# A change to a kernel

A Trainium2 kernel in raw Bass. Each change is traced through the code before it is run; then its result is given, and at the end why.

## The inputs

From the reference program:

~~~python
kernel_name = 'mk_dlrm_tower_d1_rec_r8_31a26a'
~~~

The reference program's inputs, by name, type and shape:

~~~text
r_dense: float32 [2048, 128]
ids: int32 [2048, 26]
tbl_0: float32 [12500, 128]
tbl_1: float32 [12500, 128]
tbl_2: float32 [1000, 128]
tbl_3: float32 [1250, 128]
tbl_4: float32 [12500, 128]
tbl_5: float32 [12500, 128]
tbl_6: float32 [1000, 128]
tbl_7: float32 [1000, 128]
tbl_8: float32 [1250, 128]
tbl_9: float32 [12500, 128]
tbl_10: float32 [1000, 128]
tbl_11: float32 [125000, 128]
tbl_12: float32 [12500, 128]
tbl_13: float32 [12500, 128]
tbl_14: float32 [1250, 128]
tbl_15: float32 [12500, 128]
tbl_16: float32 [1000, 128]
tbl_17: float32 [12500, 128]
tbl_18: float32 [1250, 128]
tbl_19: float32 [1000, 128]
tbl_20: float32 [1000, 128]
tbl_21: float32 [1000, 128]
tbl_22: float32 [1000, 128]
tbl_23: float32 [1000, 128]
tbl_24: float32 [1000, 128]
tbl_25: float32 [1000, 128]
W_top1: float32 [479, 512]
b_top1: float32 [512]
W_top2: float32 [512, 256]
b_top2: float32 [256]
W_top3: float32 [256, 1]
~~~

## The kernel

This version passes the check below. Parts that the changes do not touch are left out, as marked.

~~~python
from contextlib import ExitStack
import concourse.bass as bass
from concourse import mybir
F32 = mybir.dt.float32
F32R = mybir.dt.float32r
F16 = mybir.dt.float16
I32 = mybir.dt.int32
U32 = mybir.dt.uint32
ALU = mybir.AluOpType
ACT = mybir.ActivationFunctionType
P = 128
ONEHOT = 10
RING = 4
MAX_ROUND = 4
BLOCKS = 4
def plan(table_rows):
# ... lines 17 to 19 left out
    first = ONEHOT - 7
    onehot = sorted(small[-7:] + small[:first])
# ... lines 22 to 30 left out
def pair_weight_pieces(nv, half, per_chunk):
# ... lines 32 to 36 left out
    for n in range(half):
        pieces.append((triu(n, nv - half + n), 1, (nv - 1) // per_chunk, (nv - 1) % per_chunk * half + n, 1))
        m = nv - half + n
        while m < nv - 1:
            cnt = min(nv - 1 - m, per_chunk - m % per_chunk)
            pieces.append((triu(n, m + 1), cnt, m // per_chunk, m % per_chunk * half + n + nv - m - 1, half - 1))
            m += cnt
    return pieces
def dlrm_tower(nc, r_dense, ids, tables, W1, b1, W2, b2, W3, out):
    B, NT = ids.shape
    D = r_dense.shape[1]
    F1, F2 = W1.shape[1], W2.shape[1]
    NV = NT + 1
    HALF = (NV - 1) // 2
    PAIRS = NV * HALF
    TILES = B // P
    UNITS = TILES // 2
    END = UNITS - 1
    Q = 2 * P
    NJ, NI = 4, P // 4
    F1C, F2C = F1 // P, F2 // P
    PC = -(-PAIRS // P)
# ... lines 59 to 66 stand in the diff
    onehot, rounds = plan([t.shape[0] for t in tables])
    NR = len(rounds)
    flat = [n for r in rounds for n in r]
    place = {n: i for i, n in enumerate(flat)}
    dense_round = [r for r in range(NR) if 0 in rounds[r]][0]
    V = tables[onehot[0]].shape[0]
    CH = 8
    VP = V // CH
    VP16 = VP // 16 * 16
    assert VP * CH == V and VP <= P and V <= 2048 and D == P and F1C == 4 and F2C == 2 and K % 2 == 0
    assert NV % 2 == 1 and MC * PC == NV and KP <= P and 18 * NV <= 500 and dense_round == NR - 1
    w1_pieces = pair_weight_pieces(NV, HALF, MC)
    STORED = 16 * NJ
    SHUFFLED = 16 * (PC + 1)
# ... lines 81 to 87 stand in the diff
        def psum(name, shape, dt):
            return ctx.enter_context(nc.psum_tensor(name, shape, dt))
        def sem(name):
            return ctx.enter_context(nc.semaphore(name))
        T = sb("T", [P, 3, P, NV], F32)
        tab_hi = sb("tab_hi", [P, K, CH, D], F32R)
        tab_lo = sb("tab_lo", [P, K, CH, D], F32R)
        hot = sb("hot", [P, 2, CH, Q], F32R)
        rows = sb("rows", [P, 2, len(flat), D], F32)
        gram = sb("gram", [P, 2, NV, Q // NJ], F32)
        pairs = sb("pairs", [P, 2, PC, Q], F32)
        dense = sb("dense", [P, 2, Q], F32)
        w1 = sb("w1", [P, PC + 1, F1], F32)
        w2 = sb("w2", [P, F1C, F2], F32)
        w3 = sb("w3", [P, F2], F32)
        bias1 = sb("bias1", [P, F1C], F32)
        bias2 = sb("bias2", [P, F2], F32)
        h1 = sb("h1", [P, F1C, Q], F32)
# ... lines 106 to 112 stand in the diff
        ids_hot = spare[:, 2 * CH * D:2 * CH * D + K * (TILES - 1) + P]
        ident_half = spare[0:K, 5 * CH * D // 2:5 * CH * D // 2 + P * K // 2].bitcast(F16).rearrange("p (k o) -> p k o", k=K)
        ids_t = rows[:, 1, IDS_PLACE:].rearrange("p n d -> p (n d)").bitcast(F16)[0:K, 0:B]
        def table_at(region, first):
            return region[:, first:first + CH * D].rearrange("p (c d) -> p c d", c=CH)
        gram_flat = gram[:].rearrange("p s n q -> p (s n q)")
        raw_slots = [table_at(spare, i * CH * D) for i in range(2)] + [table_at(gram_flat, i * CH * D) for i in range(3)]
        whole_raw = [table_at(w1[:].rearrange("p c f -> p (c f)"), 0), table_at(pairs[:].rearrange("p a c q -> p (a c q)"), 0),
                     table_at(h1[:].rearrange("p f q -> p (f q)"), 0)]
        in_turn = [k for k in range(K) if k not in WHOLE]
        raw = [whole_raw[WHOLE.index(k)] if k in WHOLE else raw_slots[in_turn.index(k) % len(raw_slots)] for k in range(K)]
        look_ps = psum("look_ps", [P, RING, 512], F32)
        gram_ps = psum("gram_ps", [P, 2, 512], F32)
        mlp_ps = psum("mlp_ps", [P, 2, 2, Q], F32)
        steps = gram_ps[:, 1, 500:500 + CH]
        ids_first_landed = sem("ids_first_landed")
        ids_landed = sem("ids_landed")
# ... lines 130 to 136 stand in the diff
        shuffled = [sem(f"shuffled{i}") for i in range(2)]
        dots_last_stored = [sem(f"dots_last_stored{l}") for l in range(2)]
        shuffled_last = [[sem(f"shuffled_last{l}_{c}") for c in range(PC)] for l in range(2)]
        stored = sem("stored")
        ident_zero = sem("ident_zero")
# ... lines 142 to 147 stand in the diff
        ids_turned = sem("ids_turned")
        ids_t_ready = sem("ids_t_ready")
        ids_spread = sem("ids_spread")
        ids_relative = sem("ids_relative")
        hi_ready = sem("hi_ready")
        lo_ready = sem("lo_ready")
        hot_ready = sem("hot_ready")
        hot_looked = sem("hot_looked")
        turned = sem("turned")
        look_free = sem("look_free")
        dense_ready = sem("dense_ready")
        steps_ready = sem("steps_ready")
        gram_done = sem("gram_done")
        gram_free = sem("gram_free")
        l1_done = sem("l1_done")
        h1_ready = sem("h1_ready")
        l2_done = sem("l2_done")
        biased = sem("biased")
        y_ready = sem("y_ready")
# ... lines 167 to 169 left out
            return 1 + u % 2
        def T_tile(u, l):
            return T[:, l * second(u)]
# ... lines 173 to 209 stand in the diff
            return [mlp_ps[:, 1].rearrange("p f q -> p (f q)"), gram_ps[:, 0], gram_ps[:, 1],
                    mlp_ps[:, 0].rearrange("p f q -> p (f q)"), look_ps[:, 3]][j]
        def ids_bank(g):
# ... lines 213 to 216 left out
        def last_l1(l, f):
            if l == 0:
                return look_ps[:, f // 2, f % 2 * P:(f % 2 + 1) * P]
            return [mlp_ps[:, 0, 0], mlp_ps[:, 1, 0], gram_ps[:, 0], gram_ps[:, 1]][f][:, 0:P]
        def last_l2(l):
            return look_ps[:, 2 + l, 0:F2]
        def dots_store(rows_dram, j, first, end):
            at = 64 * (j // 2) + NV * (j % 2)
            return (rows_dram.rearrange("m n (j i) -> m n j i", j=NJ)[:, :, j],
                    gram[at:at + NV, j % 2, :, first:end])
        def pairs_load(rows_dram, c, dst):
            samples, step = rows_dram.shape[2], NV + 1
            count = min(MC, NV - 1 - MC * c)
            src = rows_dram.rearrange("m n s -> (m n s)")[(MC * c * step + 1) * samples:
                                                          ((MC * c + count) * step + 1) * samples]
            src = src.rearrange("(m x) -> m x", m=count)[:, 0:HALF * samples]
            return dst[0:count * HALF], src.rearrange("m (k s) -> m k s", k=HALF)
        def far_load(rows_dram, dst):
            first, step = (NV - HALF) * NV, NV + 1
            return (dst[KP - HALF:KP],
                    rows_dram.rearrange("m n s -> (m n) s")[first:first + (HALF - 1) * step + 1:step])
        def pieces(u, l):
            ends = [9, 18, 27, NI] if u == END and l == 1 else [6, 14, 23, NI]
            return list(zip([0] + ends, ends))
# ... lines 241 to 244 left out
        def _(sp):
            def load_raw(k):
                if k not in WHOLE and in_turn.index(k) >= len(raw_slots):
                    sp.wait_ge(lo_ready, in_turn.index(k) - len(raw_slots) + 1)
                src = tables[onehot[k]].rearrange("(p c) d -> p c d", c=CH)
                sp.dma_start(raw[k][0:VP16], src[0:VP16]).then_inc(raw_landed[k], 16)
                sp.dma_start(raw[k][VP16:VP], src[VP16:VP]).then_inc(raw_landed[k], 16)
            def load_dense(u, l):
                t = 2 * u + l
# ... lines 254 to 264 stand in the diff
                        sp.dma_start(w1[r:r + step * (cnt - 1) + 1:step, c, :], W1[w_row:w_row + cnt, :]
                                     ).then_inc(weights_landed, 16)
            def load_small_weights():
                sp.dma_start(w1[:, PC, :], W1[PAIRS:PAIRS + D, :]).then_inc(weights_landed, 16)
                with nc.allow_non_contiguous_dma(reason="a few hundred words"):
                    sp.dma_start(bias1[:], b1.rearrange("(c p) -> p c", p=P)).then_inc(weights_landed, 16)
                sp.dma_start(w3[:], W3.rearrange("f o -> o f").to_broadcast([P, F2])).then_inc(weights_landed, 16)
                sp.dma_start(bias2[:], b2.rearrange("(o f) -> o f", o=1).to_broadcast([P, F2])).then_inc(weights_landed, 16)
            def shuffle(u):
                if u >= 2:
                    sp.wait_ge(shuffled[u % 2], SHUFFLED * (u // 2))
# ... lines 276 to 281 stand in the diff
                for c in range(PC):
                    sp.dma_start(*pairs_load(dots[u % 2], c, pairs[0:KP, u % 2, c])).then_inc(shuffled[u % 2], 16)
                sp.dma_start(*far_load(dots[u % 2], pairs[0:KP, u % 2, PC - 1])).then_inc(shuffled[u % 2], 16)
            def shuffle_last(l, groups, chunks):
                sp.wait_ge(gram_free, BLOCKS * (2 * END + l + 1))
                for j in groups:
                    sp.dma_start(*dots_store(dots_last[l], j, l * NI, (l + 1) * NI)).then_inc(dots_last_stored[l], 16)
                if l == 0:
                    sp.wait_ge(l1_done, 2 * (END - 1))
                sp.wait_ge(dots_last_stored[l], STORED)
                for c in chunks:
                    sp.dma_start(*pairs_load(dots_last[l], c, last_pairs(l, c))).then_inc(shuffled_last[l][c], 16)
                if l == 0:
                    sp.dma_start(*far_load(dots_last[l], last_pairs(l, PC - 1))).then_inc(shuffled_last[l][PC - 1], 16)
            sp.dma_start(ids_first[:], ids_v[:, 0, :]).then_inc(ids_first_landed, 16)
            sp.dma_start(ids_all[:], ids_v).then_inc(ids_landed, 16)
            for k in range(8):
                load_raw(k)
# ... lines 300 to 324 stand in the diff
            shuffle_last(1, range(NJ // 2), range(0, PC, 2))
            sp.wait_ge(y_ready, 2 * UNITS)
            sp.dma_start(out.rearrange("(p t) o -> p (t o)", p=P), y[:]).then_inc(stored, 16)
            sp.wait_ge(stored, 16)
        @block.gpsimd
        def _(pool):
            nc.gpsimd.memset(ident[:], 0.0).then_inc(ident_zero, 1)
            pool.wait_ge(ident_zero, 1)
            nc.gpsimd.affine_select(out=ident[:], in_=ident[:], compare_op=ALU.not_equal, fill=1.0, base=0,
# ... lines 334 to 339 stand in the diff
                if t == 1:
                    pool.wait_ge(ids_landed, 16)
                index = ids_first if t == 0 else ids_all[:, t]
                for r in range(NR):
                    if t >= 2:
# ... lines 345 to 353 stand in the diff
                        ).then_inc(rows_landed[t % 2][r], 16)
            for t in range(TILES):
                gather(t)
        @block.vector
        def _(dve):
            def split(k):
                dve.wait_ge(hi_ready, hi_count(k))
                if k in WHOLE:
                    dve.wait_ge(hot_looked, look_count(0, k))
                for c in range(0, CH, 2):
                    minus = nc.vector.tensor_tensor(tab_lo[:VP, k, c:c + 2], raw[k][:VP, c:c + 2],
# ... lines 365 to 389 stand in the diff
                    dve.wait_ge(l1_done, 2 * (u - 1))
                dve.wait_ge(look_free, use_of["turn", u, l, dense_round] + 1)
                if u == END:
                    dst = dense[:, u % 2, l * P:(l + 1) * P].rearrange("p (g s i) -> p g s i", g=2, s=2)
                else:
                    dst = dense[:, u % 2].rearrange("p (g s l i) -> p l g s i", g=2, s=2, l=2)[:, l]
                nc.vector.tensor_copy(dst, T_tile(u, l)[:, :, 0].rearrange("p (g i s) -> p g s i", g=2, s=2)
                                      ).then_inc(dense_ready, 1)
            def gram_out(u, l, parts=range(BLOCKS)):
                if u == 0 and l == 0:
                    dve.wait_ge(lo_ready, len(in_turn))
                if u > 0 and l == 0 and 0 in parts:
                    dve.wait_ge(dots_stored, STORED * u)
                for b in parts:
                    first, end = pieces(u, l)[b]
                    dve.wait_ge(gram_done, BLOCKS * (2 * u + l) + b + 1)
# ... lines 406 to 419 left out
            def last_y_out(l):
                dve.wait_ge(l2_done, UNITS + l)
                if l == 0:
                    nc.vector.tensor_tensor(last_l2(l), last_l2(l), bias2[:], ALU.add).then_inc(biased, 1)
                    dve.wait_ge(biased, UNITS)
                nc.vector.scalar_tensor_tensor(last_l2(l), last_l2(l), 0.0, w3[:], ALU.max, ALU.mult,
                                               accum_out=y[:, 2 * END + l:2 * END + l + 1]).then_inc(y_ready, 1)
            nc.vector.memset(ids_hot[:, K * TILES:], 0.0).then_inc(ids_hot_ready, 1)
            nc.vector.memset(hot[:VP, 1, 0:2].bitcast(F32), 0.0).then_inc(zeros_ready, 1)
            dve.wait_ge(ident_ready, 1)
            nc.vector.tensor_copy(ident_half, ident[0:K, 0:K].rearrange("p (k o) -> p k o", o=1).to_broadcast([K, K, P])
                                  ).then_inc(ident_half_ready, 1)
            dve.wait_ge(ids_landed, 16)
            ids_hot_v = ids_hot[:, 0:K * TILES].rearrange("p (t k) -> p t k", k=K)
            nc.vector.tensor_copy(ids_hot_v[:, :, 0:1], ids_all[:, :, onehot[0]:onehot[0] + 1]).then_inc(ids_hot_ready, 1)
# ... lines 435 to 472 stand in the diff
            for u in range(1, END):
                gram_out(u, 0, (0, 1))
# ... lines 475 to 484 stand in the diff
                    compare(u + 1, 8)
                    compare(u + 1, 9)
                    gram_out(u, 1, (2, 3))
                    compare(u + 2, 0)
# ... lines 489 to 496 stand in the diff
            dense_out(END, 1)
            gram_out(END, 1)
            y_out(END - 1)
# ... lines 500 to 502 left out
        def _(act):
            def hi_out(k):
                act.wait_ge(raw_landed[k], 32)
# ... lines 506 to 517 stand in the diff
                ks = sorted(looks(u)[g])
                act.wait_ge(hot_looked, max(look_count(u, k) for k in ks))
# ... lines 520 to 531 stand in the diff
                if r == dense_round and u > 0:
                    act.wait_ge(dense_ready, 2 * u - 1 + l)
                nc.scalar.copy(T_tile(u, l)[:, :, n:n + cnt].rearrange("p q n -> p n q"),
                               look_ps[:, bank_of(("turn", u, l, r)), 0:cnt * P].rearrange("p (n q) -> p n q", n=cnt)
                               ).then_inc(look_free, 1)
            def h1_out(u, half):
                if u == 0 and half == 0:
                    act.wait_ge(weights_landed, WEIGHTS)
                act.wait_ge(l1_done, 2 * u + half + 1)
                if u > 0 and half == 0:
                    act.wait_ge(l2_done, u)
                for f in l1_order(u)[half * F1C // 2:(half + 1) * F1C // 2]:
                    by_sample = h1[:, f].rearrange("p (l g i s) -> p g s l i", l=2, g=2, s=2)
                    by_pair = mlp_ps[:, f // 2, f % 2].rearrange("p (g s l i) -> p g s l i", g=2, s=2, l=2)
                    for g in range(2):
                        relu = nc.scalar.activation(by_sample[:, g], by_pair[:, g], ACT.Relu, bias=bias1[:, f:f + 1])
                    relu.then_inc(h1_ready, 1)
            def last_h1_out(l):
                for step in range(F1C if l else F1C // 2):
                    act.wait_ge(l1_done, 2 * END + 2 * l + step + 1)
                    for f in ([step] if l else [2 * step, 2 * step + 1]):
                        nc.scalar.activation(h1[:, f, l * P:(l + 1) * P].rearrange("p (g i s) -> p g s i", g=2, s=2),
                                             last_l1(l, f).rearrange("p (g s i) -> p g s i", g=2, s=2),
                                             ACT.Relu, bias=bias1[:, f:f + 1]).then_inc(h1_ready, 1)
            def last_store(groups):
                act.wait_ge(gram_free, BLOCKS * TILES)
# ... lines 558 to 565 left out
            nc.scalar.copy(ids_t[:, 0:Q], mlp_ps[0:K, 0, 0]).then_inc(ids_t_ready, 1)
# ... lines 567 to 571 left out
            look_out(0, 0)
            for g in range(4):
                cnt = min(2, UNITS - 1 - 2 * g)
                act.wait_ge(ids_turned, g + 2)
                nc.scalar.copy(ids_t[:, (2 * g + 1) * Q:(2 * g + 1 + cnt) * Q], ids_bank(g)[0:K, 0:cnt * Q]
                               ).then_inc(ids_t_ready, cnt)
            hi_out(6)
            look_out(0, 1)
            turn_out(0, 0, 0)
            hi_out(5)
            hi_out(7)
            hi_out(8)
# ... lines 584 to 590 stand in the diff
            turn_out(0, 0, 3)
            turn_out(0, 0, 4)
            look_out(0, 5)
            turn_out(0, 1, 0)
            turn_out(0, 1, 1)
            look_out(1, 0)
            turn_out(0, 1, 2)
            look_out(1, 1)
# ... lines 599 to 618 stand in the diff
                look_out(u + 1, 2)
                if u == 1:
                    h1_out(u - 1, 0)
# ... lines 622 to 630 stand in the diff
            turn_out(END, 1, 0)
            turn_out(END, 1, 1)
            h1_out(END - 1, 0)
# ... lines 634 to 641 left out
        @block.tensor
        def _(pe):
            def take_bank(key):
# ... lines 645 to 671 stand in the diff
                pe.wait_ge(rows_landed[l][r], 16 * (len(rounds[r]) - (r == dense_round)) * (u + 1))
                bank = take_bank(("turn", u, l, r))
                for i, n in enumerate(rounds[r]):
                    mm = pe.transpose(look_ps[:, bank, i * P:(i + 1) * P], rows[:, l, place[n], :], ident[:])
                mm.then_inc(turned, 1)
            def products(u, l, b):
                t = 2 * u + l
                if b == 0:
# ... lines 680 to 691 stand in the diff
                    for g in range(2):
                        at = (i - first) * 2 * NV
                        mm = pe.matmul(gram_ps[64 * g:64 * g + 2 * NV, b % 2, at:at + 2 * NV], src[:, g, i],
                                       src[:, g, i], start=True, stop=True)
                mm.then_inc(gram_done, 1)
            def layer1(u, first, end):
                for i in range(first, end):
# ... lines 699 to 708 left out
                    kk = P if c == PC else KP
                    rhs = dense[:, u % 2] if c == PC else pairs[:kk, u % 2, c]
                    mm = pe.matmul(mlp_ps[:, f * 2 // F1C, f % 2], w1[:kk, c, f * P:(f + 1) * P], rhs,
                                   start=(c == 0), stop=(c == PC))
                    if c == PC and f % 2 == 1:
                        mm.then_inc(l1_done, 1)
            def layer2(u, tiles=range(2)):
                pe.wait_ge(h1_ready, F1C * (u + 1))
                for l in tiles:
                    for c in range(F1C):
                        mm = pe.matmul(mlp_ps[:, 0, l], h1[:, c, l * P:(l + 1) * P], w2[:, c],
                                       start=(c == 0), stop=(c == F1C - 1))
                if l == 1:
                    mm.then_inc(l2_done, 1)
            def last_layer1(l):
                def product(f, c, first):
                    if c == PC:
                        rhs, kk = dense[:, END % 2, l * P:(l + 1) * P], P
                    else:
                        pe.wait_ge(shuffled_last[l][c], 32 if c == PC - 1 else 16)
                        rhs, kk = pairs[:KP, END % 2, c, l * P:(l + 1) * P], KP
# ... lines 730 to 732 left out
                if l == 0:
                    for f in range(F1C):
                        for c in (PC, *range(PC)):
                            mm = product(f, c, PC)
                        if f % 2 == 1:
                            mm.then_inc(l1_done, 1)
# ... lines 739 to 741 left out
                for c in range(PC):
                    for f in range(F1C):
                        mm = product(f, c, PC)
                        if c == PC - 1:
                            mm.then_inc(l1_done, 1)
            def last_layer2(l):
                for c in range(F1C):
                    pe.wait_ge(h1_ready, F1C * (END + l) + c + 1)
                    mm = pe.matmul(last_l2(l), h1[:, c, l * P:(l + 1) * P], w2[:, c],
                                   start=(c == 0 and l == 0), stop=(c == F1C - 1))
                mm.then_inc(l2_done, 1)
            def idle_products(n, wide):
                zeros = hot[:VP, 1, 0:wide].rearrange("p c q -> p (c q)")
                for _ in range(n):
                    mm = pe.matmul(look_ps[:, 2, 0:wide * Q], hot[:VP, 1, 0, 0:P], zeros, start=True, stop=True)
# ... lines 757 to 763 left out
            for t in range(2):
                mm = turn_ids(t, mlp_ps[:, 0, 0, t * P:(t + 1) * P])
            mm.then_inc(ids_turned, 1)
            pe.wait_ge(ident_half_ready, 1)
            pe.wait_ge(ids_t_ready, 1)
            for k in range(K):
                mm = pe.matmul(spread_bank(k // 2)[:, k % 2 * Q:(k % 2 + 1) * Q], ident_half[:, k], ids_t[:, 0:Q],
                               start=True, stop=True)
                if k % 2 == 1:
                    mm.then_inc(ids_spread, 1)
            idle_products(1, 2)
            idle_products(2, 1).then_inc(zeros_used, 1)
            look(0, 0)
            pe.wait_ge(ids_relative, K)
            for t in range(2, TILES):
                g, at = (t // 2 - 1) // 2, (t - 2) % 4
                mm = turn_ids(t, ids_bank(g)[:, at * P:(at + 1) * P])
                if at == 3 or t == TILES - 1:
                    mm.then_inc(ids_turned, 1)
# ... lines 783 to 786 left out
            look(0, 3)
            turn(0, 0, 2)
            look(0, 4)
            turn(0, 0, 3)
            turn(0, 0, 4)
            look(0, 5)
            pe.wait_ge(ids_t_ready, UNITS)
            turn(0, 1, 0)
            for b in range(BLOCKS):
                products(0, 0, b)
            turn(0, 1, 1)
            look(1, 0)
            turn(0, 1, 2)
            look(1, 1)
# ... lines 801 to 816 stand in the diff
                products(u, 0, 1)
                look(u + 1, 0)
                products(u, 0, 2)
                products(u, 0, 3)
                look(u + 1, 1)
# ... lines 822 to 825 left out
                look(u + 1, 2)
# ... lines 827 to 830 left out
                if u + 1 < END:
                    products(u, 1, 0)
                    products(u, 1, 1)
# ... lines 834 to 845 stand in the diff
                for r in range(3, NR):
                    turn(u + 1, 0, r)
                layer2(u - 1, [1])
            turn(END, 1, 0)
            for b in range(BLOCKS):
# ... lines 851 to 858 left out
            for b in range(BLOCKS):
# ... lines 860 to 863 left out
            pe.wait_ge(y_ready, 2 * (UNITS - 1))
            pe.wait_ge(gram_free, BLOCKS * TILES)
# ... lines 866 to 884 left out
~~~

## The check

Each version is built for the chip and then run in the instruction-level simulator with its race detector on. The run must end, and the outputs must be finite and agree with the reference within bounds. A version can fail by a data race, a semaphore race, a deadlock, NaN or inf, wrong values, a read of memory that it has not written, or a refusal by the build. The simulator fills memory that was never written with NaN and refuses most reads of bytes that still belong to an earlier tile. The race detector takes semaphore waits and drains, with what follows from them, as order. Queue order serves between TensorE's matmuls and transposes, except in the row-tile case below; on another engine it does not order a compute instruction's write after an earlier compute instruction's read, whatever the distance. It also counts as data races, when nothing orders them, two engines on one PSUM bank and 32-partition quadrant, reads included; two matmuls from different row tiles of one tiling mode into one bank and quadrant; and two Pool instructions in which different Q7 cores both read or both write the same 16 partitions, the cores being counted from each operand's start partition. A wait on an engine's compute instruction covers its earlier compute instructions. Most reads of SBUF or PSUM bytes last written under another tensor's name are refused, padding included.

## Change 1, to the kernel above

~~~diff
--- before.py
+++ after.py
@@ -59,8 +59,13 @@
     MC = NV // PC
     KP = MC * HALF
     K = ONEHOT
-    LOOKS_FIRST = ((1, 0), (3, 2), (5, 4), (6, 7), (8,), (9,))
-    LOOKS = ((0, 2), (4, 6), (7, 8), (9, 1), (3,), (5,))
+    FIRST = ((1, 0), (3, 2), (5, 4), (6, 7), (8,), (9,))
+    SECOND = ((0,), (2,), (6, 7), (4,), (8, 9), (1,), (3,), (5,))
+    LOW = (0, 1, 2, 3, 4)
+    HIGH = (8, 9, 5, 6, 7)
+    LAST = ((0, 1), (2, 3), (4,))
+    PARKED = {0: 0, 1: 1, 2: 2, 3: 3, 4: 4, 8: 5, 9: 6, 5: 2, 6: 3, 7: 4}
+    PLACES = 5
     WHOLE = (1, 3, 5)
     LEADING = (0, 1, 2, 3, 4, 6, 5, 7, 8, 9)
     IDS_PLACE = 7
@@ -81,7 +86,7 @@
     WEIGHTS = 16 * (len(w1_pieces) + 5)
     dots = nc.dram_tensor("dots", (2, NV, NV, Q), F32, kind="Internal").ap()
     dots_last = nc.dram_tensor("dots_last", (2, NV, NV, P), F32, kind="Internal").ap()
-    ids_rows = nc.dram_tensor("ids_rows", (UNITS, K, Q), F16, kind="Internal").ap()
+    ids_rows = nc.dram_tensor("ids_rows", (K, B), F16, kind="Internal").ap()
     with ExitStack() as ctx:
         def sb(name, shape, dt):
             return ctx.enter_context(nc.sbuf_tensor(name, shape, dt))
@@ -106,7 +111,9 @@
         y = sb("y", [P, TILES], F32)
         ids_all = sb("ids_all", [P, TILES, NT], I32)
         ids_first = sb("ids_first", [P, NT], I32)
-        ids_near = sb("ids_near", [P, 2, K, Q], F16)
+        ids_near = sb("ids_near", [P, PLACES, 2 * Q], F16)
+        park = sb("park", [P, 7, Q], F32)
+        numbers = sb("numbers", [P, CH], F32)
         ident = sb("ident", [P, P], F32)
         minus_row = sb("minus_row", [P, 1], F32)
         spare = T[:, 2].rearrange("p q n -> p (q n)")
@@ -130,7 +137,7 @@
         dense_landed = [sem(f"dense_landed{l}") for l in range(2)]
         rows_landed = [[sem(f"rows_landed{l}_{r}") for r in range(NR)] for l in range(2)]
         ids_rows_stored = sem("ids_rows_stored")
-        ids_near_landed = [sem(f"ids_near_landed{i}") for i in range(2)]
+        ids_near_landed = [sem(f"ids_near_landed{i}") for i in range(PLACES)]
         raw_landed = [sem(f"raw_landed{k}") for k in range(K)]
         weights_landed = sem("weights_landed")
         dots_stored = sem("dots_stored")
@@ -142,6 +149,8 @@
         ident_ready = sem("ident_ready")
         ident_half_ready = sem("ident_half_ready")
         minus_row_ready = sem("minus_row_ready")
+        numbers_ready = sem("numbers_ready")
+        unparked = sem("unparked")
         zeros_ready = sem("zeros_ready")
         zeros_used = sem("zeros_used")
         ids_hot_ready = sem("ids_hot_ready")
@@ -173,37 +182,53 @@
         def T_unit(u):
             return T[:, 0:second(u) + 1:second(u)]
         def looks(u):
-            return LOOKS if u else LOOKS_FIRST
+            if u < 2:
+                return (FIRST, SECOND)[u]
+            return LAST if u == END else tuple((k,) for k in (HIGH, LOW)[u % 2])
+        def wide(u, k):
+            return 0 < u < END and (u > 1 or k in LOW)
+        def hands(u):
+            return [(k, h) for g in looks(u) for k in g for h in range(2 if wide(u, k) else 1)]
+        def hands_before(u):
+            return sum(len(hands(v)) for v in range(u))
         def by_steps(u, at):
             return u >= 3 and at not in (3, 9)
-        looked_first = [k for g in LOOKS_FIRST for k in g]
-        looked = [k for g in LOOKS for k in g]
         def look_count(u, k):
-            return K * u + (looked if u else looked_first).index(k) + 1
+            return hands_before(u) + max(i for i, (kk, _) in enumerate(hands(u)) if kk == k) + 1
+        def in_unit(u):
+            return [k for g in looks(u) for k in g]
+        def ids_place(u, k):
+            i = in_unit(u).index(k)
+            if u == 1 and i < PLACES:
+                return i, 1, max(look_count(0, 2 * i), look_count(0, 2 * i + 1))
+            if u <= 2:
+                return i % PLACES, u + 1 if u == 2 else 2, look_count(1, in_unit(1)[i + (PLACES if u == 2 else -PLACES)])
+            return i, u + 1, look_count(u - 1, in_unit(u - 1)[i])
+        splits = [k for k in in_unit(0) if k not in WHOLE] + list(WHOLE)
         def hi_count(k):
             return LEADING.index(k) + 1
         def lo_count(k):
-            return looked.index(k) + 1
-        def first_half(u):
-            if u > 0:
-                return [("turn", u, 1, 0), ("look", u + 1, 0), ("look", u + 1, 1), ("turn", u, 1, 1),
-                        ("turn", u, 1, 2), ("look", u + 1, 2), ("turn", u, 1, 3), ("turn", u, 1, 4)]
-            return [("turn", u, 1, 0), ("turn", u, 1, 1), ("look", u + 1, 0), ("turn", u, 1, 2), ("look", u + 1, 1),
-                    ("turn", u, 1, 3), ("turn", u, 1, 4), ("look", u + 1, 2)]
-        def second_half(u):
-            if u > 0:
-                return [("look", u + 1, g) for g in (3, 4, 5)] + [("turn", u + 1, 0, r) for r in range(NR)]
-            return [("turn", u + 1, 0, 0), ("turn", u + 1, 0, 1), ("look", u + 1, 3), ("turn", u + 1, 0, 2),
-                    ("turn", u + 1, 0, 3), ("look", u + 1, 4), ("turn", u + 1, 0, 4), ("look", u + 1, 5)]
+            return splits.index(k) + 1
+        def cycle(u):
+            if u == 0:
+                return [("turn", 0, 1, 0), ("turn", 0, 1, 1), ("look", 1, 0), ("turn", 0, 1, 2), ("look", 1, 1),
+                        ("turn", 0, 1, 3), ("turn", 0, 1, 4), ("look", 1, 2), ("look", 1, 3),
+                        ("turn", 1, 0, 0), ("look", 1, 4), ("turn", 1, 0, 1), ("turn", 1, 0, 2), ("look", 1, 5),
+                        ("turn", 1, 0, 3), ("look", 1, 6), ("turn", 1, 0, 4), ("look", 1, 7)]
+            return ([("turn", u, 1, 0), ("look", u + 1, 0), ("look", u + 1, 1), ("turn", u, 1, 1),
+                     ("turn", u, 1, 2), ("look", u + 1, 2), ("turn", u, 1, 3), ("turn", u, 1, 4)]
+                    + [("look", u + 1, g) for g in range(3, len(looks(u + 1)))]
+                    + [("turn", u + 1, 0, r) for r in range(NR)])
         START = [("look", 0, 0), ("look", 0, 1), ("turn", 0, 0, 0), ("look", 0, 2), ("turn", 0, 0, 1),
                  ("look", 0, 3), ("turn", 0, 0, 2), ("look", 0, 4), ("turn", 0, 0, 3), ("turn", 0, 0, 4),
                  ("look", 0, 5)]
         order = list(START)
         for u in range(END):
-            order += first_half(u) + second_half(u)
+            order += cycle(u)
         order += [("turn", END, 1, r) for r in range(NR)]
         use_of = {key: i for i, key in enumerate(order)}
-        assert NR == 5 and K == 10 and len(use_of) == len(order) == UNITS * (len(LOOKS) + 2 * NR)
+        assert NR == 5 and K == 10 and len(use_of) == len(order) == sum(len(looks(u)) + 2 * NR for u in range(UNITS))
+        assert all(sorted(HIGH)[i] == LOW[-1] + 1 + i for i in range(PLACES))
         def bank_of(key):
             return use_of[key] % RING
         def spread_bank(j):
@@ -254,11 +279,13 @@
                 if u > 0:
                     sp.wait_ge(turned, NR * (t - 1))
                 sp.dma_start(rows[:, l, place[0], :], dense_v[:, t, :]).then_inc(dense_landed[l], 16)
-            def load_ids_near(u):
-                if u >= 2:
-                    sp.wait_ge(hot_ready, K * (u - 1))
-                sp.dma_start(ids_near[:, u % 2], ids_rows[u:u + 1].rearrange("u k q -> u (k q)")
-                             .to_broadcast([P, K * Q])).then_inc(ids_near_landed[u % 2], 16)
+            def load_ids_near(u, first, end):
+                for k in in_unit(u)[first:end]:
+                    place, _, used = ids_place(u, k)
+                    cols = 2 * Q if wide(u, k) else Q
+                    sp.wait_ge(hot_ready, used)
+                    sp.dma_start(ids_near[:, place, 0:cols], ids_rows[k:k + 1, u * Q:u * Q + cols]
+                                 .to_broadcast([P, cols])).then_inc(ids_near_landed[place], 16)
             def load_pair_weights(c):
                 for w_row, cnt, chunk, r, step in w1_pieces:
                     if chunk == c:
@@ -276,6 +303,8 @@
                 sp.wait_ge(gram_free, 2 * BLOCKS * (u + 1))
                 for j in range(NJ):
                     sp.dma_start(*dots_store(dots[u % 2], j, 0, 2 * NI)).then_inc(dots_stored, 16)
+                if u + 2 < UNITS:
+                    load_ids_near(u + 2, *((0, 2) if u == 0 else (4, 5)))
                 if u >= 2:
                     sp.wait_ge(l1_done, 2 * (u - 1))
                 sp.wait_ge(dots_stored, STORED * (u + 1))
@@ -300,25 +329,31 @@
             load_dense(0, 0)
             load_raw(8)
             sp.wait_ge(ids_t_ready, UNITS)
-            sp.dma_start(ids_rows.rearrange("u k q -> k u q"), ids_t.rearrange("k (u q) -> k u q", u=UNITS)
-                         ).then_inc(ids_rows_stored, 16)
+            sp.dma_start(ids_rows, ids_t).then_inc(ids_rows_stored, 16)
             load_raw(9)
             sp.wait_ge(ids_rows_stored, 16)
-            load_ids_near(1)
+            load_ids_near(1, 0, 5)
             load_dense(0, 1)
             load_small_weights()
             load_pair_weights(2)
             for u in range(END):
                 load_dense(u + 1, 0)
-                if u + 2 < UNITS:
-                    load_ids_near(u + 2)
+                if u == 0:
+                    load_ids_near(1, 5, 7)
+                elif u + 2 < UNITS:
+                    load_ids_near(u + 2, 0, 3)
                 load_dense(u + 1, 1)
+                if u == 0:
+                    load_ids_near(1, 7, 10)
+                elif u + 2 < UNITS:
+                    load_ids_near(u + 2, 3, 4)
                 if u == 0:
                     sp.wait_ge(lo_ready, lo_count(WHOLE[0]))
                     load_pair_weights(0)
                     sp.wait_ge(lo_ready, lo_count(WHOLE[1]))
                 shuffle(u)
                 if u == 0:
+                    load_ids_near(2, 2, 5)
                     load_pair_weights(1)
                     sp.dma_start(w2[:], W2.rearrange("(c p) f -> p c f", p=P)).then_inc(weights_landed, 16)
             shuffle_last(0, range(NJ), range(PC))
@@ -334,6 +369,40 @@
                                     pattern=[[-1, P]], channel_multiplier=1).then_inc(ident_ready, 1)
             nc.gpsimd.iota(minus_row[:], pattern=[[0, 1]], base=0, channel_multiplier=-CH,
                            allow_small_or_imprecise_dtypes=True).then_inc(minus_row_ready, 1)
+            nc.gpsimd.iota(numbers[:], pattern=[[1, CH]], base=0, channel_multiplier=CH,
+                           allow_small_or_imprecise_dtypes=True).then_inc(numbers_ready, 1)
+            def progress(u):
+                def looked(hand):
+                    return hot_looked, hands_before(u + 1) + min(hand, len(hands(u + 1)))
+                t = 2 * u
+                return [(gram_done, BLOCKS * t + 1), (gram_done, BLOCKS * t + 2), looked(1), looked(2),
+                        (gram_done, BLOCKS * t + 3), (gram_done, BLOCKS * t + 4), looked(3), looked(4),
+                        (turned, NR * (t + 1) + 2), (l1_done, 2 * u - 1), (turned, NR * (t + 1) + 3),
+                        looked(5), looked(6), (turned, NR * (t + 1) + 5), (l1_done, 2 * u),
+                        (gram_done, BLOCKS * t + 5), (gram_done, BLOCKS * t + 6), looked(7), looked(8),
+                        (gram_done, BLOCKS * t + 7), (gram_done, BLOCKS * t + 8), looked(9), looked(10),
+                        (turned, NR * (t + 2) + 3), (turned, NR * (t + 2) + 5)]
+            def keep_pace(t, r):
+                u, l = t // 2 - 1, t % 2
+                if t == 0:
+                    if r == 4:
+                        pool.wait_ge(hot_looked, 2)
+                elif t == 1:
+                    pool.wait_ge(hot_looked, (2, 4, 6, 8, 9)[r])
+                elif t == 2:
+                    if r == 1:
+                        pool.wait_ge(gram_done, 3)
+                    else:
+                        pool.wait_ge(hot_looked, (10, 0, 12, 14, 16)[r])
+                elif t == 3:
+                    if r == 1:
+                        pool.wait_ge(gram_done, 6)
+                    else:
+                        pool.wait_ge(hot_looked, (17, 0, 19, 21, 22)[r])
+                else:
+                    step = (5, 8, 10, 13, 16, 17, 20, 23, 26, 28)[NR * l + r] - (6, 5, 4, 2, 1, 0)[u - 1]
+                    steps_u = progress(u) + (progress(u + 1) if u < END else [])
+                    pool.wait_ge(*steps_u[max(step, 0)])
             def gather(t):
                 if t == 0:
                     pool.wait_ge(ids_first_landed, 16)
@@ -345,9 +414,11 @@
                         pool.wait_ge(turned, NR * (t - 2) + r + 1)
                     if t == 1 and r == 2:
                         pool.wait_ge(ids_rows_stored, 16)
-                    for n in rounds[r]:
+                    for i, n in enumerate(rounds[r]):
                         if n == 0:
                             continue
+                        if i == (1 if r < NR - 1 else 2):
+                            keep_pace(t, r)
                         pool.indirect_dma_start(
                             rows[:, t % 2, place[n], :], None, tables[n - 1],
                             bass.IndirectOffsetOnAxis(ap=index[:, n - 1:n].bitcast(U32), axis=0),
@@ -365,25 +436,35 @@
                                                     tab_hi[:VP, k, c:c + 2].bitcast(F32), ALU.subtract)
                 minus.then_inc(lo_ready, 1)
             def compare(u, at):
-                k = (looked if u else looked_first)[at]
+                k, h = hands(u)[at]
+                count = hands_before(u) + at
+                slot = count % 2
                 if u == 0:
                     dve.wait_ge(ids_relative, k // 2 * 2 + 2)
                 else:
-                    dve.wait_ge(ids_relative, K * (u + 1))
-                if K * u + at >= 2:
-                    dve.wait_ge(hot_looked, K * u + at - 1)
-                elif at == 1:
-                    dve.wait_ge(zeros_used, 1)
-                if by_steps(u, at):
-                    if u == 3 and at == 0:
-                        dve.wait_ge(steps_ready, CH)
-                    near = ids_near[:VP, u % 2, k:k + 1].to_broadcast([VP, CH, Q])
-                    eq = nc.vector.tensor_tensor(hot[:VP, at % 2], near, steps[:VP].rearrange(
-                        "p (c q) -> p c q", q=1).to_broadcast([VP, CH, Q]), ALU.is_equal)
+                    place, loads, _ = ids_place(u, k)
+                    dve.wait_ge(ids_near_landed[place], 16 * loads)
+                if count >= 2:
+                    dve.wait_ge(hot_looked, count - 1)
+                if u == 1 and at == 0:
+                    dve.wait_ge(numbers_ready, 1)
+                if u == 3 and at == 0:
+                    dve.wait_ge(steps_ready, 1)
+                first, cols = (4 * h, 2 * Q) if wide(u, k) else (0, Q)
+                parts = CH * Q // cols
+                rows_hot = hot[:VP, slot].rearrange("p c q -> p (c q)").rearrange("p (c q) -> p c q", q=cols)
+                if u == 0:
+                    near = ids_near[:VP, k // 2, k % 2 * Q:(k % 2 + 1) * Q]
+                    for c in range(CH):
+                        eq = nc.vector.tensor_scalar(rows_hot[:, c], near, float(c), None, ALU.is_equal)
+                elif by_steps(u, at):
+                    near = ids_near[:VP, place, 0:cols].rearrange("p (c q) -> p c q", c=1).to_broadcast([VP, parts, cols])
+                    eq = nc.vector.tensor_tensor(rows_hot, near, steps[:VP, first:first + parts].rearrange(
+                        "p (c q) -> p c q", q=1).to_broadcast([VP, parts, cols]), ALU.is_equal)
                 else:
-                    for c in range(CH):
-                        eq = nc.vector.tensor_scalar(hot[:VP, at % 2, c], ids_near[:VP, u % 2, k], float(c), None,
-                                                     ALU.is_equal)
+                    for c in range(parts):
+                        eq = nc.vector.tensor_scalar(rows_hot[:, c], ids_near[:VP, place, 0:cols],
+                                                     numbers[:VP, first + c:first + c + 1], None, ALU.is_equal)
                 eq.then_inc(hot_ready, 1)
             def dense_out(u, l):
                 if u >= 2:
@@ -435,38 +516,39 @@
             nc.vector.tensor_copy(ids_hot_v[:, :, 1:3], ids_all[:, :, onehot[1]:onehot[2] + 1]).then_inc(ids_hot_ready, 1)
             nc.vector.tensor_copy(ids_hot_v[:, :, 3:], ids_all[:, :, onehot[3]:onehot[-1] + 1]).then_inc(ids_hot_ready, 1)
             compare(0, 0)
-            split(looked_first[1])
+            split(in_unit(0)[1])
             compare(0, 1)
-            split(looked_first[3])
+            split(in_unit(0)[3])
             compare(0, 2)
             compare(0, 3)
-            split(looked_first[5])
+            split(in_unit(0)[5])
             compare(0, 4)
-            split(looked_first[6])
+            split(in_unit(0)[6])
             compare(0, 5)
             for at in range(6, K):
                 if at > 6:
-                    split(looked_first[at])
+                    split(in_unit(0)[at])
                 compare(0, at)
             dve.wait_ge(ids_t_ready, UNITS)
-            for c in range(CH):
-                nc.vector.memset(steps[:, c:c + 1], float(c)).then_inc(steps_ready, 1)
+            dve.wait_ge(numbers_ready, 1)
+            nc.vector.tensor_copy(steps, numbers[:]).then_inc(steps_ready, 1)
             compare(1, 0)
             dense_out(0, 0)
             gram_out(0, 0, (0, 1))
             compare(1, 1)
             gram_out(0, 0, (2, 3))
             split(WHOLE[0])
-            for at in range(2, 7):
+            for at in range(2, 9):
                 compare(1, at)
             dense_out(0, 1)
             gram_out(0, 1, (0, 1))
-            compare(1, 7)
+            compare(1, 9)
             gram_out(0, 1, (2, 3))
             split(WHOLE[1])
-            compare(1, 8)
+            compare(1, 10)
             split(WHOLE[2])
-            compare(1, 9)
+            for at in range(11, 15):
+                compare(1, at)
             compare(2, 0)
             dense_out(1, 0)
             compare(2, 1)
@@ -475,10 +557,8 @@
                 compare(u + 1, 2)
                 compare(u + 1, 3)
                 gram_out(u, 0, (2, 3))
-                compare(u + 1, 4)
-                compare(u + 1, 5)
-                compare(u + 1, 6)
-                compare(u + 1, 7)
+                for at in range(4, min(8, len(hands(u + 1)))):
+                    compare(u + 1, at)
                 dense_out(u, 1)
                 if u + 1 < END:
                     gram_out(u, 1, (0, 1))
@@ -489,8 +569,6 @@
                     compare(u + 2, 1)
                 else:
                     gram_out(u, 1)
-                    compare(u + 1, 8)
-                    compare(u + 1, 9)
                 dense_out(u + 1, 0)
                 y_out(u - 1)
             gram_out(END, 0)
@@ -506,12 +584,8 @@
                 nc.scalar.copy(tab_hi[:VP, k], raw[k][:VP]).then_inc(hi_ready, 1)
             def spread_out(j):
                 act.wait_ge(ids_spread, j + 1)
-                nc.scalar.activation(ids_near[:VP, 0, 2 * j:2 * j + 2], spread_bank(j)[:VP].rearrange(
-                    "p (k q) -> p k q", k=2), ACT.Identity, bias=minus_row[:VP]).then_inc(ids_relative, 2)
-            def make_relative(u):
-                act.wait_ge(ids_near_landed[u % 2], 16 * ((u + 1) // 2))
-                nc.scalar.activation(ids_near[:VP, u % 2], ids_near[:VP, u % 2], ACT.Identity,
-                                     bias=minus_row[:VP]).then_inc(ids_relative, K)
+                nc.scalar.activation(ids_near[:VP, j], spread_bank(j)[:VP], ACT.Identity, bias=minus_row[:VP]
+                                     ).then_inc(ids_relative, 2)
             def look_out(u, g):
                 if g == 0 and u > 0:
                     act.wait_ge(gram_done, BLOCKS * (2 * u - 1))
@@ -520,12 +594,21 @@
                 n0 = onehot[ks[0]] + 1
                 src = look_ps[:, bank_of(("look", u, g))]
                 if len(ks) == 1:
-                    nc.scalar.copy(T_unit(u)[:, :, :, n0], src[:, 0:Q].rearrange("p (l q) -> p l q", l=2)
-                                   ).then_inc(look_free, 1)
+                    now = nc.scalar.copy(T_unit(u)[:, :, :, n0], src[:, 0:Q].rearrange("p (l q) -> p l q", l=2))
+                    if wide(u, ks[0]):
+                        now = nc.scalar.copy(park[:, PARKED[ks[0]]], src[:, Q:2 * Q])
                 else:
                     n1 = onehot[ks[1]] + 1
-                    nc.scalar.copy(T_unit(u)[:, :, :, n0:n1 + 1:n1 - n0].rearrange("p l q n -> p n l q"),
-                                   src.rearrange("p (n l q) -> p n l q", n=2, l=2)).then_inc(look_free, 1)
+                    now = nc.scalar.copy(T_unit(u)[:, :, :, n0:n1 + 1:n1 - n0].rearrange("p l q n -> p n l q"),
+                                         src.rearrange("p (n l q) -> p n l q", n=2, l=2))
+                now.then_inc(look_free, 1)
+            def unpark(u):
+                sets = [(5, 6, 7, 8, 9)] if u % 2 else [(0,), (1, 2), (3, 4)]
+                for ks in sets:
+                    n, at, cnt = onehot[ks[0]] + 1, PARKED[ks[0]], len(ks)
+                    now = nc.scalar.copy(T_unit(u)[:, :, :, n:n + cnt].rearrange("p l q n -> p n l q"),
+                                         park[:, at:at + cnt].rearrange("p n (l q) -> p n l q", l=2))
+                now.then_inc(unparked, 1)
             def turn_out(u, l, r):
                 n, cnt = rounds[r][0], len(rounds[r])
                 act.wait_ge(turned, NR * (2 * u + l) + r + 1)
@@ -584,7 +667,6 @@
             look_out(0, 2)
             turn_out(0, 0, 1)
             hi_out(9)
-            make_relative(1)
             look_out(0, 3)
             turn_out(0, 0, 2)
             look_out(0, 4)
@@ -599,20 +681,22 @@
             turn_out(0, 1, 3)
             turn_out(0, 1, 4)
             look_out(1, 2)
-            make_relative(2)
+            look_out(1, 3)
             turn_out(1, 0, 0)
+            look_out(1, 4)
             turn_out(1, 0, 1)
-            look_out(1, 3)
             turn_out(1, 0, 2)
+            look_out(1, 5)
             turn_out(1, 0, 3)
-            look_out(1, 4)
+            look_out(1, 6)
             turn_out(1, 0, 4)
-            look_out(1, 5)
+            look_out(1, 7)
             for u in range(1, END):
                 turn_out(u, 1, 0)
                 look_out(u + 1, 0)
                 look_out(u + 1, 1)
                 turn_out(u, 1, 1)
+                unpark(u + 1)
                 if u > 1:
                     h1_out(u - 1, 0)
                 turn_out(u, 1, 2)
@@ -622,9 +706,7 @@
                 turn_out(u, 1, 3)
                 turn_out(u, 1, 4)
                 h1_out(u - 1, 1)
-                if u + 2 < UNITS:
-                    make_relative(u + 2)
-                for g in (3, 4, 5):
+                for g in range(3, len(looks(u + 1))):
                     look_out(u + 1, g)
                 for r in range(NR):
                     turn_out(u + 1, 0, r)
@@ -645,27 +727,35 @@
                 if use_of[key] >= RING:
                     pe.wait_ge(look_free, use_of[key] - RING + 1)
                 return bank_of(key)
-            def look(u, g, tables=slice(None)):
+            def look(u, g):
                 bank = take_bank(("look", u, g))
-                for k in looks(u)[g][tables]:
-                    at, slot = sorted(looks(u)[g]).index(k), (look_count(u, k) - 1) % 2
-                    dst = look_ps[:, bank, at * Q:(at + 1) * Q]
-                    pe.wait_ge(hot_ready, look_count(u, k))
+                for k in looks(u)[g]:
+                    at, count = sorted(looks(u)[g]).index(k), look_count(u, k)
                     if u == 0 and k in WHOLE:
+                        dst = look_ps[:, bank, at * Q:(at + 1) * Q]
+                        pe.wait_ge(hot_ready, count)
                         pe.wait_ge(raw_landed[k], 32)
                         for c in range(CH):
-                            mm = pe.matmul(dst, raw[k][:VP, c], hot[:VP, slot, c].bitcast(F32),
+                            mm = pe.matmul(dst, raw[k][:VP, c], hot[:VP, (count - 1) % 2, c].bitcast(F32),
                                            start=(c == 0), stop=(c == CH - 1))
                         mm.then_inc(hot_looked, 1)
                         continue
                     if u <= 1:
                         pe.wait_ge(hi_ready, hi_count(k))
                         pe.wait_ge(lo_ready, lo_count(k))
-                    for c in range(CH):
-                        for half, w in enumerate((tab_hi, tab_lo)):
-                            mm = pe.matmul(dst, w[:VP, k, c], hot[:VP, slot, c],
-                                           start=(c == 0 and half == 0), stop=(c == CH - 1 and half == 1))
-                    mm.then_inc(hot_looked, 1)
+                    halves, cols = (2, 2 * Q) if wide(u, k) else (1, Q)
+                    dst = look_ps[:, bank, at * Q:at * Q + cols]
+                    for h in range(halves):
+                        hand = count - halves + h
+                        pe.wait_ge(hot_ready, hand + 1)
+                        rows_hot = hot[:VP, hand % 2].rearrange("p c q -> p (c q)").rearrange("p (c q) -> p c q", q=cols)
+                        parts = CH // halves
+                        for i in range(parts):
+                            c = h * parts + i
+                            for half, w in enumerate((tab_hi, tab_lo)):
+                                mm = pe.matmul(dst, w[:VP, k, c], rows_hot[:, i],
+                                               start=(c == 0 and half == 0), stop=(c == CH - 1 and half == 1))
+                        mm.then_inc(hot_looked, 1)
             def turn(u, l, r):
                 if r == dense_round:
                     pe.wait_ge(dense_landed[l], 16 * (u + 1))
@@ -680,12 +770,15 @@
                     pe.wait_ge(look_free, use_of["turn", u, l, NR - 1] + 1)
                     if l == 0:
                         pe.wait_ge(look_free, use_of["look", u, len(looks(u)) - 1] + 1)
+                        if u > 1:
+                            pe.wait_ge(unparked, u - 1)
                 if BLOCKS * t + b >= 2:
                     pe.wait_ge(gram_free, BLOCKS * t + b - 1)
                 if t == 0 and b == 0:
-                    pe.wait_ge(steps_ready, CH)
+                    pe.wait_ge(steps_ready, 1)
                 if b % 2 == 1 and 1 < u < END:
-                    pe.wait_ge(hot_ready, K * (u + 1) + (2 if l == 0 else 8) + (b == 3 and (l == 0 or u + 1 < END)))
+                    pe.wait_ge(hot_ready, hands_before(u + 1) + min(2 if l == 0 else 8, len(hands(u + 1)) - 1)
+                               + (b == 3 and (l == 0 or u + 1 < END)))
                 src = T_tile(u, l).rearrange("p (g i s) n -> p g i (s n)", g=2, s=2)
                 first, end = pieces(u, l)[b]
                 for i in range(first, end):
@@ -801,16 +894,18 @@
             turn(0, 1, 3)
             turn(0, 1, 4)
             look(1, 2)
+            look(1, 3)
             for b in range(BLOCKS):
                 products(0, 1, b)
             turn(1, 0, 0)
+            look(1, 4)
             turn(1, 0, 1)
-            look(1, 3)
             turn(1, 0, 2)
+            look(1, 5)
             turn(1, 0, 3)
-            look(1, 4)
+            look(1, 6)
             turn(1, 0, 4)
-            look(1, 5)
+            look(1, 7)
             for u in range(1, END):
                 turn(u, 1, 0)
                 products(u, 0, 0)
@@ -834,12 +929,10 @@
                     look(u + 1, 3)
                     products(u, 1, 2)
                     products(u, 1, 3)
+                    look(u + 1, 4)
                 else:
                     for b in range(BLOCKS):
                         products(u, 1, b)
-                    look(u + 1, 3)
-                look(u + 1, 4)
-                look(u + 1, 5)
                 for r in range(3):
                     turn(u + 1, 0, r)
                 layer2(u - 1, [0])
~~~

### Trace

1. Diff in order.
- Constants: FIRST, SECOND, LOW, HIGH, LAST, PARKED and PLACES replace LOOKS.
- DRAM: `ids_rows` becomes (K, B).
- SBUF: `ids_near` becomes [P, 5, 512] F16; `park` [P, 7, Q] and `numbers` [P, CH] are new.
- Semaphores: five `ids_near_landed`, plus `numbers_ready` and `unparked`.
- Planning: hands, `ids_place`, `splits` and `cycle` are new.
- SP: the id loads are per table, in slices.
- Pool: an iota, and `keep_pace` waits.
- DVE: `compare` is rewritten, `steps` is copied, and the unit-1 order is longer.
- ACT: `make_relative` is gone; `look_out` parks and `unpark` is added.
- PE: `look` takes wide hands, `products` waits change, and the look order changes.

2. Sizes. NV=27, PC=3, MC=9, Q=256; four ids banks with cnt 2,2,2,1 give UNITS=8, END=7, B=2048. SBUF bytes per partition:
- T 41472, tabs 81920, hot 16384, rows (17 places) 17408, gram 13824, pairs 6144, dense 2048;
- w1 8192, w2 4096, w3 1024, biases 1040, h1 4096, y 64, ids_all 1664, ids_first 104;
- ids_near 5120, park 7168, numbers 32, ident and minus_row 516.
The sum is 212316. The Trainium skill's SBUF page gives about 208 KiB usable, 212992, so it fits narrowly.

3. Hands. Unit 0 has 10 and unit 1 has 15 (0,2,4,1,3 wide). Units 2 to 6 have 10 each and unit 7 has 5. `hands_before` is 10, 25, 35, 45, 55, 65, 75, and the total is 80. LOW wide in unit 1 covers units 1 and 2; HIGH in unit 2 covers 2 and 3; HIGH in unit 6 covers 6 and 7; LAST does LOW for 7. Coverage is complete. A wide hand is 4×512, the 2048 words of a slot, and its output is 512 fp32, one bank. `start` holds only at c=0 of h=0.

4. Do the id loads count correctly? Place 0 is loaded for unit 1 index 0 (16), index 5 (32) and unit 2 (48), then u+1 times. The SP waits are `hot_ready` 2,4,6,8,10, then 12,14, then 15,16,18, then 19,20,22,24,25. Each names the last compare of the place's old ids, and DVE had waited for the earlier landing. The last wide slice ends at 6*256+512=2048. Nothing is out of range.

5. Can SP, DVE and PE block one another? `hot_ready` 18 is compare(1,7), which needs `hot_looked` 16 from look(1,2), before any product of tile 1. `hot_ready` 25 needs `hot_looked` 23, which look(1,6)'s first hand gives. In a middle trip u=3, products(3,0,3) waits 45+3, and compare(4,2) needs only look(4,0)'s first hand, issued before it. No cycle appears. The PE and ACT ring orders both match `cycle(u)`.

6. `steps` lies in gram bank 1, read by DVE while PE may write odd blocks. At u=6, products(6,1,1) waits `75 + min(8, 4)` = 79, while compare(7,4), the 80th, reads `steps`. Is that open? PE issues `look(u + 1, 2)` first, and table 4 there waits `hot_ready` 80. That earlier wait on the same queue closes it.

7. Now `compare`'s head. Before: `if K * u + at >= 2: ... elif at == 1: dve.wait_ge(zeros_used, 1)`. After: only `if count >= 2: dve.wait_ge(hot_looked, count - 1)`. What did the lost wait protect? `idle_products` reads `hot[:VP, 1, 0:wide]` and `hot[:VP, 1, 0, 0:P]`, and the last such product carries `.then_inc(zeros_used, 1)`. compare(0,1) has count=1 and slot=1, so it writes all of `hot[:VP, 1]`.

8. Does another wait order them? compare(0,1) handles k=0 and waits `ids_relative` ≥ 2. That comes from spread_out(0), which waits `ids_spread` ≥ 1, the increment after only the k=1 spread matmul. PE still has eight spread matmuls before `idle_products(1, 2)`. compare(0,0) has k=1 and the same wait. Between them split(0) waits `hi_ready` ≥ 1, reached through `raw_landed[0]` on ACT, which is independent of the idle products. Even if ACT did every spread_out first, `ids_spread` 5 still precedes the idle products on PE. The first `hot_looked` wait is at count 2, after compare(0,1). No printed wait is left on `zeros_used`; unseen ACT lines could order this, for instance by waiting on it, but nothing shown does. PE's reads of hot slot 1 and DVE's write of it are unordered.

9. `park`, as a second place. unpark(2) on ACT reads park[1:3] for tables 1 and 2; then turn_out(1,1,2), and look_out(2,2) writes `park[:, PARKED[5]]`, slot 2. With turn(1,1,0) as use a, look(2,2) is use a+5, and its bank wait is `look_free` ≥ a+2, covering ACT only through look_out(2,0). unpark follows use a+3. The `hot_ready` for its hands comes from DVE, which has not waited on `unparked`. The sole `unparked` wait is PE's products(2,0,0), later. ACT queue order does not order a write after an earlier read under this check, so this is a second race, repeated in units 3 to 6 on slot 2 and others.

10. unpark's own inputs: unit 1 last parks table 3 in look_out(1,6), use a-3. turn_out(1,1,1) follows PE's wait `look_free` ≥ a, covering it. The T writes of unpark follow look_out(u+1,0)'s `gram_done` wait. Tables 1,2 and 3,4 and 5 to 9 occupy adjacent columns, as the `ids_hot` copies show. This read side is sound.

11. Operands: fp32 `numbers` as a [P,1] scalar is legal, and both of its readers follow a `numbers_ready` wait. `steps` is written by DVE as fp32 into PSUM, after `ids_t_ready`. These close.

12. Weighing. The build should go through and no deadlock was found. The first fault met is the dropped `zeros_used` wait in step 7, at the very start, with the `park` reuse of step 9 behind it. Both are unordered accesses to SBUF, so the forecast is a data race report on `hot` slot 1.

Verdict before the run: it fails with a data race (chance of passing: 4 in 100).

### Result

The version failed with a data race.

~~~text
RaceCondition: Single-core race (core 0)
WRITE(hot) without proper synchronization with prior op READ(hot) which is PE instruction #17, but this WRITE is only synchronized with PE instructions through #16.
Prior Instruction I-2472 :  PE Matmult out=[dt.float32@look_ps_set+1024:[[2048, 128], [1, 512]]] in=[dt.float32r@hot_set+2048:[[4096, 125], [1, 512]], dt.float32r@hot_set+2048:[[4096, 125], [1, 128]]] start_tensor_calc=True stop_tensor_calc=True tile_size=(128, 128) tile_position=(0, 0) 
Current Instruction I-1302 : DVE TensorScalarPtr wait:S[ids_relative]>=2 out=[dt.float32r@hot_set+2048:[[4096, 125], [1, 256]]] in=[dt.float16@ids_near_set:[[2560, 125], [1, 256]], 0] op0=AluOpType.is_equal reverse0=False op1=AluOpType.bypass reverse1=False apply_transpose=False is_tensor_scalar_addr=False is_scalar_tensor_tensor=False is_tensor_tensor_scan=False negate_second_output=False 
~~~

## Trying a fix

Steps 7 and 8: I-2472, PE #17, is `idle_products(1, 2)` reading 512 words of `hot` slot 1; I-1302 is `compare(0, 1)` writing there, ordered only through #16. Step 9's `park` reuse needs `unparked`. Pool's last pace wait additionally asks `hot_looked` 82 of 80.

~~~diff
--- before.py
+++ after.py
@@ -374,5 +374,5 @@
             def progress(u):
                 def looked(hand):
-                    return hot_looked, hands_before(u + 1) + min(hand, len(hands(u + 1)))
+                    return hot_looked, min(hands_before(u + 1) + min(hand, len(hands(u + 1))), hands_before(UNITS))
                 t = 2 * u
                 return [(gram_done, BLOCKS * t + 1), (gram_done, BLOCKS * t + 2), looked(1), looked(2),
@@ -447,4 +447,6 @@
                 if count >= 2:
                     dve.wait_ge(hot_looked, count - 1)
+                elif count == 1:
+                    dve.wait_ge(zeros_used, 1)
                 if u == 1 and at == 0:
                     dve.wait_ge(numbers_ready, 1)
@@ -597,4 +599,6 @@
                     now = nc.scalar.copy(T_unit(u)[:, :, :, n0], src[:, 0:Q].rearrange("p (l q) -> p l q", l=2))
                     if wide(u, ks[0]):
+                        if u > 1 and g >= 2:
+                            act.wait_ge(unparked, u - 1)
                         now = nc.scalar.copy(park[:, PARKED[ks[0]]], src[:, Q:2 * Q])
                 else:
~~~

`zeros_used` follows every idle read, and PE needs no `compare(0, 1)` before it. `unparked` reaches u - 1 in `unpark(u)`, earlier on ACT than `look_out(u, 2)`. Tile 15, round 4 picks entry 28, `looked(2)` of `progress(7)`, 80 + 2; the cap makes it 80, reached in trip 6. Counts and space otherwise stay. A race hidden behind the first, in lines left out, is the remaining risk, so passing is somewhat likelier than not. Chance of passing: 77 in 100.

The patched version passed the check.

The check passed, so the `hot` race is gone and no later fault shows. The `park` wait and the cap were not tested apart, and the patched version was not run on a chip. The second hunk, in `compare`, cures the reported race by restoring the old order. In `g >= 2`, only `g` 2 needs the wait. The cap replaces a target that cannot be reached with the semaphore's final total; whether Pool meets that wait at all rests on left-out `rounds[4]`.

## Why change 1 failed

The check's rule decides the case: a write must be ordered after another engine's earlier read. Before the change, `elif at == 1: dve.wait_ge(zeros_used, 1)` gave that order; the increment comes with the last idle product.

A second rule of the check covers `park`: on ACT, queue order does not put a write after an earlier read, so `look_out(u, 2)` needs a wait or an explicit drain, here the wait on `unparked`.

By the code, a chip would lose nothing to the reported pair: the idle products go to `look_ps[:, 2]`, PE only reads `hot`, and the next use of that bank in the ring's order is the transposes of `turn(0, 0, 0)`, which must overwrite what they find, since the ring's banks hold old data at every later turn of the passing version; so the idle values are discarded (inferred, not run).

The trace in hindsight. Steps 7 and 8 decided it, including that `ids_spread` 5 still precedes the idle products. Step 5's "No cycle appears" and step 12's "no deadlock was found" left `keep_pace` untraced. Pool would hang on its last pacing wait if the last round has a third member at index 2 (the dense entry 0 counts in that index); its contents are left out. The patched version caps the target at 80. Step 9's race on `park` recounts right for slot 2, though no message shows it. Its "and others" does not hold: `look(u + 1, 3)` waits for `look_free` a+5, which covers `turn_out(u, 1, 2)` and so the earlier `unpark(u + 1)`. Step 10 recounts right. Size and load counts hold.

To carry over. When a wait ladder is rewritten with new counters, match every old branch to a new one and ask what each dropped wait protected, dummy reads included. Also compare the largest target of each new pacing wait with the semaphore's final total.
